# A change to a kernel

A Trainium2 kernel in raw Bass. Each change is traced through the code before it is run; then its result is given, and at the end why.

## The inputs

The reference program's inputs, by name, type and shape:

~~~text
x: float32 [2, 1024, 256]
ctx_1024: float32 [2, 77, 256]
mask_BxS2_bf0: bool [2, 77]
g_xattn: float32 [1]
g_ffn: float32 [1]
L0_xattn_wq: float32 [256, 256]
L0_xattn_bq: float32 [256]
L0_xattn_wk: float32 [256, 256]
L0_xattn_bk: float32 [256]
L0_xattn_wv: float32 [256, 256]
L0_xattn_bv: float32 [256]
L0_xattn_wo: float32 [256, 256]
L0_xattn_bo: float32 [256]
L0_ffn_Wr: float32 [256, 8]
L0_ffn_br: float32 [8]
L0_ffn_ln_g: float32 [256]
L0_ffn_ln_b: float32 [256]
L0_ffn_W1: float32 [8, 256, 1024]
L0_ffn_b1: float32 [8, 1024]
L0_ffn_W2: float32 [8, 1024, 256]
L0_ffn_b2: float32 [8, 256]
~~~

## The kernel

This version passes the check below. Parts that the changes do not touch are left out, as marked.

~~~python
from contextlib import ExitStack
import concourse.bass as bass
from concourse import mybir
F32 = mybir.dt.float32
F32R = mybir.dt.float32r
BF16 = mybir.dt.bfloat16
I32 = mybir.dt.int32
U8 = mybir.dt.uint8
ALU = mybir.AluOpType
ACT = mybir.ActivationFunctionType
AX = mybir.AxisListType
B, S, D = 2, 1024, 256
H, DH = 16, 16
LK = 77
E, F = 8, 1024
T = B * S
NT = T // 128
TPB = NT // B
NS = NT + E - 1
NC = 10
EA = 4
# ... lines 22 to 47 left out
def flamingo(nc, x, ctx_in, mask, g_x, g_f, wq, bq, wk, bk, wv, bv, wo, bo,
# ... lines 49 to 53 left out
    with ExitStack() as ctx:
        tiles_only = ExitStack()
        def sb(name, shape, dt=F32, to=ctx):
            return to.enter_context(nc.sbuf_tensor(name, shape, dt))
        def sbt(name, shape, dt=F32):
            return sb(name, shape, dt, tiles_only)
        def sem(name):
            return ctx.enter_context(nc.semaphore(name))
# ... lines 62 to 88 left out
        brb = sbt("brb", [128, E])
        wrs = sbt("wrs", [128, 2, E])
        gates_in = sbt("gates_in", [128, 4])
        gx, tg = gates_in[:, 0:2], gates_in[:, 2:4]
        maskr = sbt("maskr", [1, B * LK], U8)
        vm = sbt("vm", [128, 18])
        pois = sbt("pois", [128, NT])
        cz = sbt("cz", [128, 2 * B])
        vcol = sbt("vcol", [128, B])
        bias0 = sbt("bias0", [128, B, LK], BF16)
        mhalf = sbt("mhalf", [128, 1])
        identb = sbt("identb", [128, 128], BF16)
        upperb = sbt("upperb", [128, 128], BF16)
        onesb = sbt("onesb", [128, 128], BF16)
        st = sbt("st", [128, 4, 8])
        st2 = sbt("st2", [128, 4, 8])
        mv1 = sbt("mv1", [128, 4, 4])
        mv2 = sbt("mv2", [128, 4, 8])
        r2 = sbt("r2", [128, NT])
        QT = sbt("QT", [128, 2, 128])
        mx = sbt("mx", [128, 2, H])
        rden = sbt("rden", [128, 2, H])
        On = OnOT[:, 0:D]
        OT = OnOT[:, D:2 * D].rearrange("p (k n) -> p k n", k=2)
        xh = sbt("xh", [128, 2, D])
        Lb = sbt("Lb", [128, 2, 4, 4, E])
        Ls = sbt("Ls", [128, 2, 4, 4])
# ... lines 116 to 121 stand in the diff
        PTf = PT[:, 0, :, :].rearrange("p c n -> p (c n)")
        R = PTf.bitcast(BF16)[:, 0:3 * NT * 24].rearrange("p (i v s) -> p i v s", v=3, s=24)
        dsp = xh[:, :, :].rearrange("p n d -> p (n d)")
        at = {"W1": [W1s, 6 * 2048], "W2": [W2s, 6 * 2048]}
        def stage(w, n, parts=128):
            buf, lo = at[w]
            at[w][1] = lo + n
            return buf[0:parts, lo:lo + n]
# ... lines 130 to 138 left out
        KT = stage("W2", 2 * LK).rearrange("p (m k) -> p m k", m=2)
# ... lines 140 to 150 left out
        pS = ctx.enter_context(nc.psum_tensor("pS", [128, 4, 512], F32))
        pT = ctx.enter_context(nc.psum_tensor("pT", [128, 2, 512], F32))
        pA = ctx.enter_context(nc.psum_tensor("pA", [128, 512], F32))
# ... lines 154 to 162 left out
        EVENTS = [
            "pe_ctxT", "pe_valid", "pe_wT", "pe_bq", "pe_wr", "pe_vcol", "pe_xT", "pe_x2T", "pe_K", "pe_V", "pe_VB", "pe_Q", "pe_S",
            "pe_PT", "pe_PV", "pe_OT", "pe_pr", "pe_lg", "pe_rank", "pe_ids", "pe_b1", "pe_zT", "pe_h",
            "pe_y",
            "act_ctxT", "act_wT", "act_XX", "act_X2", "act_KT", "act_Q", "act_P", "act_PT", "act_OT", "act_tg",
# ... lines 168 to 174 stand in the diff
            "pool_Kbd", "pool_rp", "pool_r2",
        ]
        g = {n: sem(n) for n in EVENTS}
        lgc, lbc = bcol[:, 4:6], bcol[:, 6:8]
        bqc, bkc = bcol[:, 0:2], bcol[:, 2:4]
# ... lines 180 to 183 left out
        bank = {"A": pA[:, :], "B": pB[:, :], "S0": pS[:, 0, :], "S1": pS[:, 2, :], "T0": pT[:, 0, :],
                "T1": pT[:, 1, :]}
        pctx = pA[:, 0:320].rearrange("p (k n) -> p k n", k=2)[:, :, 0:B * LK]
        pairs = cv("pair").unsqueeze(2).broadcast_to([128, 2, LK])
# ... lines 188 to 192 left out
                    nth = nth_left if step % 2 else nth_high
                    nth[step, n - 1 - step] = len(nth) + 1
        cnt, cnt0 = pT[:, 1, 128 - E:128], pA[:, 96:96 + E]
# ... lines 196 to 202 stand in the diff
        base3 = w0[:, 64:192].rearrange("p (i e) -> p i e", e=E)
        cs = w0[:, 320:320 + (NS - EA) * E].rearrange("p (s e) -> p s e", e=E)
        emp = dsp[:, 224:224 + NS - EA]
        idt = dsp[:, 192:192 + NS - EA]
        ef = dsp[:, 96:96 + NS]
        fbu = dsp[:, 128:144]
        fb, fu, f128, ef8 = dsp[:, 128:136], dsp[:, 136:144], dsp[:, 144:152], dsp[:, 152:160]
        own_fbu = dsp[:, 256:256 + 2 * G0].rearrange("p (i v) -> p i v", v=2)
        key, late, key_in = dsp[:, 280:280 + G0], dsp[:, 296:296 + G0], dsp[:, 312:312 + G0]
        t16 = w0[:, 0:128].rearrange("p (e k) -> p e k", e=2 * E)
        sel_fbu = w0[:, 0:2 * E * G0].rearrange("p (i v e) -> p i v e", v=2, e=E)
# ... lines 214 to 216 left out
        ids_early = pT[:, 1, 0:2 * EA].rearrange("p (v s) -> p v s", v=2)
        ids = pT[:, 1, 160:232].rearrange("p (v s) -> p v s", v=3)
# ... lines 219 to 222 left out
        def ranked(grp):
            lo, hi = groups[grp]
            o = pT[:, 1, 128:128 + E * (hi - lo)] if grp else pA[:, 0:E * (hi - lo)]
# ... lines 226 to 228 left out
        def x2T_bank(i):
            return pT[:, 0, 0:256] if i == NT - 2 else pT[:, 0, 256:512]
# ... lines 231 to 246 left out
        zn = [rows_in[:, 0:D], rows_in[:, D:2 * D]]
        znf = [PTl[:, 1024:1024 + D], VBf[:, 512:512 + D]]
# ... lines 249 to 279 left out
        def _(e):
            def load_w(n):
                e.dma_start(wr4[n], w_nat[n].rearrange("(k p) d -> p k d", p=128)).then_inc(d[n], 16)
            def load_x(lo, hi):
                e.dma_start(xs[:, lo:hi, 0:D],
                            x_rows[128 * lo:128 * hi, :].rearrange("(t p) d -> p t d", p=128)).then_inc(d_x(lo), 16)
# ... lines 286 to 292 left out
            e.dma_start(maskr[:, :], mask.rearrange("b k -> (b k)").unsqueeze(0)).then_inc(d["mr"], 16)
# ... lines 294 to 317 left out
            e.wait_ge(g["dve_b96"], 10)
            e.wait_ge(g["act_b96"], 15)
            e.wait_ge(g["dve_VB"], 2)
            e.wait_ge(g["dve_bcol"], 1)
# ... lines 322 to 325 left out
            e.wait_ge(g["act_wT"], 4)
# ... lines 327 to 332 left out
            e.wait_ge(g["dve_gate"], NT // 4)
# ... lines 334 to 336 left out
        def _(e):
# ... lines 338 to 353 left out
            def factor2(i):
                j = i % 4
                e.wait_ge(g["dve_mv2"], i + 1)
                e.tensor_scalar(mv2[:, j, 5:6], xs[:, i, 257:258], 1.0 + EPS, EPS * EPS, ALU.mult, ALU.add).then_inc(
# ... lines 358 to 360 left out
            def store_rows(j):
                e.wait_ge(g["pool_r2"], 4 * j + 4)
                e.wait_ge(g["dve_gate"], j + 1)
# ... lines 364 to 366 left out
            def gather(s):
                if s >= NZ:
                    e.wait_ge(g["dve_y"], s - NZ + 1)
                e.indirect_dma_start(
                    zin[s % NZ][:, :], None, scratch_early if s < EA else scratch, bass.IndirectOffsetOnAxis(ap=idxg[:, s:s + 1], axis=0)
                ).then_inc(gsem[s % NZ], 16)
# ... lines 373 to 383 left out
            for lo, v, n in ((4, ln_g, "lng"), (6, ln_b, "lnb")):
                e.dma_start(brow[lo:lo + 2, :], v.rearrange("(k p) -> k p", p=128)).then_inc(d[n], 16)
            e.dma_start(bvr, bv.unsqueeze(0)).then_inc(d["bv"], 16)
# ... lines 387 to 393 left out
            for b in range(B):
                e.tensor_copy(vnat[:, b, :, 16:17],
                              vcol[0:LK, b:b + 1].unsqueeze(1).broadcast_to([LK, H, 1])).then_inc(g["pool_V"], 1)
            for n in range(NT):
# ... lines 398 to 400 left out
                if n == 0:
# ... lines 402 to 404 left out
                    e.tensor_scalar(bob[:, :], bob[:, :], tg[:, 0:1], None, ALU.mult).then_inc(g["pool_bo"], 1)
# ... lines 406 to 410 left out
                    e.tensor_copy(iotab[:, :], cv("iota128")).then_inc(g["pool_iota"], 1)
                    e.wait_ge(d["up"], 16)
                    e.tensor_copy(upperb[:, :], upper).then_inc(g["pool_up"], 1)
                if n == 3:
                    for m in range(2):
                        e.wait_ge(g["act_KT"], m + 1)
                        e.tensor_tensor(Kbd[:, 1, m, :].rearrange("p (j k) -> p j k", j=2),
                                        KT[:, m, :].unsqueeze(1).broadcast_to([128, 2, LK]), pairs,
                                        ALU.mult).then_inc(g["pool_Kbd"], 1)
# ... lines 420 to 424 left out
                    store_rows(n // 4 - 2)
            y, z = NT - 2, NT - 1
            store_rows(2)
# ... lines 428 to 436 stand in the diff
            gather(3)
            def slot(s):
                if s:
                    scatter(s - 1)
                if s == 1:
# ... lines 442 to 444 left out
                    gather(4)
                    e.wait_ge(g["dve_ohe"], 2)
                if 1 <= s and s + 4 < NS:
                    gather(s + 4)
# ... lines 449 to 463 left out
        def _(e):
            def copy_xT(i):
# ... lines 466 to 468 left out
                e.activation(XX[:, 0:2, :].rearrange("p k n -> p (k n)"), pA[:, 0:256], ACT.Copy).then_inc(
# ... lines 470 to 482 left out
            def query(i):
                for m in range(2):
                    e.wait_ge(g["pe_Q"], 2 * i + m + 1)
                    if i:
                        e.wait_ge(g["pe_S"], i)
                    e.activation(QT[:, m, :], (pA, bank["T0"])[m][:, 0:128], ACT.Identity,
                                 bias=bqc[:, m:m + 1]).then_inc(g["act_Q"], 1)
# ... lines 490 to 493 left out
            def copy_PT(i, grp):
                bk_ = bank[("T1", "T0", "T1")[grp]]
                e.wait_ge(g["pe_PT"], 3 * i + grp + 1)
                if i >= 2:
                    e.wait_ge(g["pe_PV"], i - 1)
# ... lines 499 to 504 left out
            def copy_OT(i):
# ... lines 506 to 508 left out
                e.activation(OT[:, :, :].rearrange("p k n -> p (k n)"), pA[:, 256:512],
                             ACT.Copy).then_inc(g["act_OT"], 1)
            def gate_exp(j):
                e.wait_ge(g["dve_L0"], j + 1)
                e.activation(Lb[:, j % 2, 2, :, :], Lb[:, j % 2, 0, :, :], ACT.Exp).then_inc(g["act_ge"], 1)
            def bias_high(step, c):
                r = b96_rows[step]
                if step:
                    e.wait_ge(g["dve_b96"], nth_left[step - 1, c])
                e.activation(b96[r, D * c:D * c + D], bst[r, D * c:D * c + D], ACT.Copy).then_inc(g["act_b96"], 1)
            e.dma_start(ident, consts[:, 0:128]).then_inc(d["id"], 16)
            e.dma_start(wr4["wq"], wq.rearrange("(k p) d -> p k d", p=128)).then_inc(d["wq"], 16)
            e.wait_ge(g["pe_ctxT"], 1)
            e.activation(ctxT, pctx, ACT.Copy).then_inc(g["act_ctxT"], 1)
            copy_wT(1, "wk", "T0")
# ... lines 524 to 534 stand in the diff
            e.activation(tg[:, :], gx[:, :], ACT.Tanh).then_inc(g["act_tg"], 1)
            copy_xT(1)
            e.wait_ge(g["pe_wT"], 4)
            e.wait_ge(g["act_tg"], 1)
            e.activation(wT["wo"][:, :, :].rearrange("p k d -> p (k d)"), bank["T0"], ACT.Copy,
                         scale=tg[:, 0:1]).then_inc(g["act_wT"], 1)
            for n in range(NT):
# ... lines 542 to 552 left out
                if n + 1 < NT:
                    query(n + 1)
# ... lines 555 to 567 left out
            def places(nth, o, onehot):
                e.wait_ge(g["dve_ohs"], nth)
# ... lines 570 to 593 left out
            def layer_in(s):
                e.wait_ge(g["pe_zT"], s + 1)
                if s >= 2:
# ... lines 597 to 603 stand in the diff
                if s in (0, EA):
                    e.wait_ge(g["dve_b1"], 1 + s // EA)
                e.wait_ge(g["pe_h"], 2 * s + 1)
# ... lines 607 to 610 left out
                for c in range(4):
                    e.activation(hA[2 * (s % 2)][:, c // 2, 128 * (c % 2):128 * (c % 2) + 128],
                                 pS[:, 2 * (s % 2), 128 * c:128 * c + 128], ACT.Relu,
                                 bias=b1s[:, c, s:s + 1]).then_inc(g["act_h"], 1)
            def high(s, n):
# ... lines 616 to 621 left out
                if s == 1:
                    e.wait_ge(g["pe_PV"], NT)
# ... lines 624 to 704 left out
        def _(e):
            own = Count()
            def stats1(i, other=iter(())):
                j = i % 4
                e.wait_ge(d_x(i), 16)
                e.bn_stats(st[:, j, 0:6], xs[:, i, 0:D]).then_inc(g["dve_own"], 1)
                t = own.up()
                next(other, None)
                e.wait_ge(g["dve_own"], t)
                e.bn_aggr(mv1[:, j, 0:2], st[:, j, 0:6]).then_inc(g["dve_mv1"], 1)
            def normed1(i):
# ... lines 716 to 718 left out
                e.tensor_scalar(xh[:, i % 2, :], xs[:, i, 0:D], mv1[:, i % 4, 0:1], mv1[:, i % 4, 3:4], ALU.subtract,
                                ALU.mult).then_inc(g["dve_xh"], 1)
            def mask_bias(b):
                e.tensor_scalar(scr[:, 80:157], valid[:, b, :], -1.0, 1.0, ALU.mult, ALU.add).then_inc(
                    g["dve_own"], 1)
                e.wait_ge(g["dve_own"], own.up())
                e.tensor_tensor(scr[:, 160:160 + LK], scr[:, 80:157], cv("causal"), ALU.max).then_inc(
                    g["dve_own"], 1)
                e.wait_ge(g["dve_own"], own.up())
                e.tensor_scalar(bias0[:, b, :], scr[:, 160:160 + LK], oma, None, ALU.mult).then_inc(
                    g["dve_bias0"], 1)
            def key_blocks(m):
                e.wait_ge(g["pe_K"], m + 1)
                e.scalar_tensor_tensor(out=Kbd[:, 0, m, :].rearrange("p (j k) -> p j k", j=2),
                                       in0=pS[:, 3 * m, 0:LK].unsqueeze(1).broadcast_to([128, 2, LK]),
                                       scalar=bkc[:, m:m + 1], in1=pairs, op0=ALU.add,
                                       op1=ALU.mult).then_inc(g["dve_Kbd"], 1)
# ... lines 736 to 748 left out
            def norm(i, between=lambda: None):
                o3 = pB[:, 0:272].rearrange("p (h w) -> p h w", h=H)
                r = rden[:, i % 2, :]
                e.wait_ge(g["pe_PV"], i + 1)
                e.tensor_scalar(r.unsqueeze(2), o3[:, :, 16:17], 1e-30, None, ALU.max).then_inc(g["dve_own"], 1)
# ... lines 754 to 760 left out
                e.tensor_tensor(On[:, :].rearrange("p (h d) -> p h d", h=H), o3[:, :, 0:16],
                                r.unsqueeze(2).broadcast_to([128, H, 16]), ALU.mult).then_inc(g["dve_On"], 1)
# ... lines 763 to 774 left out
            def logits(j):
# ... lines 776 to 779 left out
                e.tensor_tensor(Lb[:, j % 2, 0, :, :], logit_bank(4 * j),
                                r2[:, 4 * j:4 * j + 4].unsqueeze(2).broadcast_to([128, 4, E]), ALU.mult).then_inc(
                    g["dve_lg"], 1)
            def router(j):
# ... lines 784 to 786 left out
                e.wait_ge(g["dve_lg"], j + 1)
                e.tensor_tensor(L, L, brb[:, :].unsqueeze(1).broadcast_to([128, 4, E]), ALU.add).then_inc(
# ... lines 789 to 792 left out
                e.tensor_reduce(top, L, AX.X, ALU.max).then_inc(g["dve_own"], 1)
# ... lines 794 to 796 left out
                e.tensor_tensor(L, L, top.unsqueeze(2).broadcast_to([128, 4, E]), ALU.subtract).then_inc(g["dve_L0"], 1)
                yield
                e.wait_ge(g["dve_L0"], j + 1)
# ... lines 800 to 804 left out
                e.tensor_reduce(arg, C, AX.X, ALU.min).then_inc(g["dve_own"], 1)
# ... lines 806 to 808 left out
                e.tensor_tensor(oh[:, 4 * j:4 * j + 4, :], e8, arg.unsqueeze(2).broadcast_to([128, 4, E]),
                                ALU.is_equal).then_inc(g["dve_oh"], 1)
            def gate(j):
                den, rec = (Ls[:, j % 2, n, :] for n in (2, 3))
                e.wait_ge(g["act_ge"], j + 1)
                e.tensor_reduce(den, Lb[:, j % 2, 2, :, :], AX.X, ALU.add).then_inc(g["dve_own"], 1)
# ... lines 815 to 821 left out
                e.scalar_tensor_tensor(out=xs[:, 4 * j:4 * j + 4, 258:259], in0=rec.unsqueeze(2), scalar=tg[:, 1:2],
                                       in1=pois[:, 4 * j:4 * j + 4].unsqueeze(2), op0=ALU.mult, op1=ALU.add).then_inc(
                    g["dve_gate"], 1)
            def centre_router():
                e.wait_ge(g["pe_wr"], 1)
                for k in range(2):
                    e.scalar_tensor_tensor(out=wrs[:, k, :], in0=pB[:, 288:288 + E], scalar=-1.0 / D, in1=wrs[:, k, :],
                                           op0=ALU.mult, op1=ALU.add).then_inc(g["dve_wr"], 1)
            def bias_left(step, c):
                r = b96_rows[step]
                e.wait_ge(g["act_b96"], nth_high[step - 1, c])
                e.tensor_tensor(bst[r, D * c:D * c + D], bst[r, D * c:D * c + D], b96[r, D * c:D * c + D],
                                ALU.subtract).then_inc(g["dve_b96"], 1)
            def value_blocks():
                for grp, bk_ in ((1, "T1"), (0, "B")):
# ... lines 837 to 839 left out
                    e.tensor_tensor(
                        VB[:, :, 5 * grp:5 * grp + 5, :],
                        bank[bk_][:, 0:510].rearrange("p (c b w) -> p b c w", c=5, b=B),
                        bmask.rearrange("p (c w) -> p c w", c=NC)[:, 5 * grp:5 * grp + 5, :].unsqueeze(1).broadcast_to(
                            [128, B, 5, 51]), ALU.mult).then_inc(g["dve_VB"], 1)
            def poison():
                for b in range(B):
# ... lines 847 to 851 left out
                    e.scalar_tensor_tensor(out=seen, in0=cv("causal"), scalar=1.0, in1=valid[:, b, :],
                                           op0=ALU.is_lt, op1=ALU.mult).then_inc(g["dve_own"], 1)
# ... lines 854 to 856 left out
                    e.tensor_reduce(cz[:, 2 * b:2 * b + 1], seen, AX.X, ALU.add).then_inc(g["dve_own"], 1)
# ... lines 858 to 872 left out
                for b in range(B):
                    for first in range(2):
                        lo, hi = (TPB * b, TPB * b + 1) if first else (TPB * b + 1, TPB * b + TPB)
                        c = 2 * b + 1 - first
                        e.tensor_scalar(pois[:, lo:hi], cz[:, c:c + 1].broadcast_to([128, hi - lo]), 0.0, None,
                                        ALU.mult).then_inc(g["dve_pois"], 1)
# ... lines 879 to 888 stand in the diff
                s_ = s128[:, 0:G0]
                first = oh[:, 0:G0, :]
                e.wait_ge(g["pe_rank"], 1)
                e.tensor_tensor(rk3, ranked(0), first, ALU.mult).then_inc(g["dve_own"], 1)
                t_rk3 = own.up()
                e.tensor_scalar(f128, cnt0, -63.5, ROUND, ALU.add, ALU.add).then_inc(g["dve_taken"], 1)
                yield
                e.wait_ge(g["dve_taken"], 1)
                e.tensor_scalar(f128, f128, ROUND, None, ALU.subtract).then_inc(g["dve_own"], 1)
# ... lines 898 to 900 left out
                e.tensor_reduce(rk, rk3, AX.X, ALU.add).then_inc(g["dve_own"], 1)
# ... lines 902 to 904 left out
                e.tensor_tensor(t16, f128.unsqueeze(1).broadcast_to([128, 2 * E, E]), cst_sums, ALU.mult).then_inc(
# ... lines 906 to 908 left out
                e.tensor_scalar(s_, rk, -63.5, ROUND, ALU.add, ALU.add).then_inc(g["dve_own"], 1)
# ... lines 910 to 912 left out
                e.tensor_reduce(fbu, t16, AX.X, ALU.add).then_inc(g["dve_own"], 1)
                t_fbu = own.up()
                e.wait_ge(g["dve_own"], t_s)
                e.tensor_scalar(s_, s_, ROUND, None, ALU.subtract).then_inc(g["dve_own"], 1)
# ... lines 917 to 919 left out
                e.tensor_scalar(fbu, fbu, 128.0 * EA, None, ALU.min).then_inc(g["dve_own"], 1)
                t_fbu = own.up()
                e.wait_ge(g["dve_own"], t_s)
                e.tensor_tensor(row_of[:, 0:G0], rk, s_, ALU.subtract).then_inc(g["dve_rank"], 1)
                yield
                e.wait_ge(g["dve_own"], t_fbu)
                e.tensor_tensor(sel_fbu, first.unsqueeze(2).broadcast_to([128, G0, 2, E]),
                                fbu.rearrange("p (v e) -> p v e", v=2).unsqueeze(1).broadcast_to([128, G0, 2, E]),
                                ALU.mult).then_inc(g["dve_own"], 1)
# ... lines 929 to 931 left out
                e.tensor_reduce(own_fbu, sel_fbu, AX.X, ALU.add).then_inc(g["dve_own"], 1)
# ... lines 933 to 935 left out
                e.tensor_tensor(key, s_, own_fbu[:, :, 0], ALU.add).then_inc(g["dve_own"], 1)
                t = own.up()
                e.tensor_tensor(ef8, fu, fb, ALU.subtract).then_inc(g["dve_own"], 1)
# ... lines 939 to 941 left out
                e.tensor_tensor(late, key, own_fbu[:, :, 1], ALU.is_ge).then_inc(g["dve_own"], 1)
# ... lines 943 to 950 left out
                e.tensor_tensor(Re[:, :, 2, :], key_in.unsqueeze(2).broadcast_to([128, G0, EA]),
                                kk[:, 0:EA].unsqueeze(1).broadcast_to([128, G0, EA]), ALU.is_equal).then_inc(
                    g["dve_ohs"], 1)
                e.scalar_tensor_tensor(out=s_, in0=late, scalar=-LATE, in1=s_, op0=ALU.mult, op1=ALU.add).then_inc(
# ... lines 955 to 957 left out
                e.wait_ge(g["dve_ohs"], 1)
                e.tensor_tensor(Re[:, :, 1, :], Re[:, :, 2, :],
                                cv("t1")[:, 0:G0].unsqueeze(2).broadcast_to([128, G0, EA]), ALU.mult).then_inc(
# ... lines 961 to 963 left out
                e.tensor_tensor(cs_early, fu.unsqueeze(1).broadcast_to([128, EA, E]),
                                kk[:, 0:EA].unsqueeze(2).broadcast_to([128, EA, E]), ALU.is_le).then_inc(
                    g["dve_own"], 1)
                e.wait_ge(g["dve_own"], own.up())
                e.tensor_reduce(ef[:, 0:EA], cs_early, AX.X, ALU.add).then_inc(g["dve_own"], 1)
                slots_known(0, EA)
            def slots_known(lo, hi):
                e.wait_ge(g["dve_own"], own.up())
                e.tensor_scalar(slot_e[:, lo:hi], ef[:, lo:hi], float(E - 1), None, ALU.min)
                e.tensor_scalar(ef[:, lo:hi], ef[:, lo:hi], float(E - 1), None, ALU.min).then_inc(g["dve_own"], 1)
# ... lines 974 to 977 left out
                e.tensor_tensor(slot_new[:, one:hi], ef[:, one:hi], ef[:, one - 1:hi - 1], ALU.not_equal).then_inc(
                    g["dve_slot"], 1)
                if lo == 0:
                    e.tensor_scalar(ohe[:, lo:hi], ef[:, lo:hi], cv("p32"), None, ALU.is_equal).then_inc(
                        g["dve_ohe"], 1)
            def late_dispatch():
                lo, hi = groups[1]
# ... lines 985 to 989 left out
                e.tensor_scalar(pc, cnt, 63.5, ROUND, ALU.add, ALU.add).then_inc(g["dve_own"], 1)
                t_pc = own.up()
                e.tensor_tensor(rk3, ranked(1), oh[:, lo:hi, :], ALU.mult).then_inc(g["dve_own"], 1)
# ... lines 993 to 1000 left out
                e.tensor_reduce(rk, rk3, AX.X, ALU.add).then_inc(g["dve_own"], 1)
# ... lines 1002 to 1004 left out
                e.tensor_tensor(t16, pc.unsqueeze(1).broadcast_to([128, 2 * E, E]), cst_sums, ALU.mult).then_inc(
# ... lines 1006 to 1008 left out
                e.tensor_scalar(s_, rk, -63.5, ROUND, ALU.add, ALU.add).then_inc(g["dve_own"], 1)
# ... lines 1010 to 1012 left out
                e.tensor_reduce(fbu, t16, AX.X, ALU.add).then_inc(g["dve_own"], 1)
                t_16 = own.up()
                e.wait_ge(g["dve_own"], t_s)
                e.tensor_scalar(s_, s_, ROUND + LATE, None, ALU.subtract).then_inc(g["dve_own"], 1)
# ... lines 1017 to 1022 left out
                e.tensor_copy(ends, fu).then_inc(g["dve_own"], 1)
                own.up()
                e.wait_ge(g["dve_own"], t_s)
                e.scalar_tensor_tensor(out=row_of[:, lo:hi], in0=rk, scalar=-LATE, in1=s_, op0=ALU.add,
                                       op1=ALU.subtract).then_inc(g["dve_rank"], 1)
                yield
                e.wait_ge(g["dve_own"], t_b)
                e.tensor_tensor(base3, oh[:, :, :], base.unsqueeze(1).broadcast_to([128, NT, E]), ALU.mult).then_inc(
# ... lines 1031 to 1034 left out
                e.tensor_reduce(pos, base3, AX.X, ALU.add).then_inc(g["dve_own"], 1)
# ... lines 1036 to 1038 left out
                e.tensor_tensor(s128, s128, pos, ALU.add).then_inc(g["dve_own"], 1)
# ... lines 1040 to 1042 left out
                for hf, (i0, i1) in enumerate(HALVES):
                    e.tensor_tensor(ohs_half[hf], s128[:, i0:i1].unsqueeze(2).broadcast_to([128, i1 - i0, 24]),
                                    kk.unsqueeze(1).broadcast_to([128, i1 - i0, 24]), ALU.is_equal).then_inc(
                        g["dve_ohs"], 1)
                yield
                for hf, (i0, i1) in enumerate(HALVES):
                    e.wait_ge(g["dve_ohs"], hf + 2)
                    e.tensor_tensor(R[:, i0:i1, 1, :], ohs_half[hf],
                                    cv("t1")[:, i0:i1].unsqueeze(2).broadcast_to([128, i1 - i0, 24]),
                                    ALU.mult).then_inc(g["dve_R1"], 1)
                row_hots(1)
                yield
                e.tensor_tensor(cs, ends.unsqueeze(1).broadcast_to([128, NL, E]),
                                kk[:, 0:NL].unsqueeze(2).broadcast_to([128, NL, E]), ALU.is_le).then_inc(
                    g["dve_own"], 1)
                e.wait_ge(g["dve_own"], own.up())
                e.tensor_reduce(ef[:, EA:NS], cs, AX.X, ALU.add).then_inc(g["dve_own"], 1)
# ... lines 1060 to 1062 left out
                e.tensor_copy(idt, ids[:, 1, 0:NL]).then_inc(g["dve_own"], 1)
                e.wait_ge(g["dve_own"], own.up())
                e.tensor_tensor(idxg[:, EA:NS], idt, ids[:, 0, 0:NL], ALU.add).then_inc(g["dve_idxg"], 1)
                e.tensor_scalar(emp, ids[:, 2, 0:NL], 0.5, 8192.0, ALU.is_lt, ALU.mult).then_inc(g["dve_own"], 1)
                e.wait_ge(g["dve_own"], own.up())
                e.tensor_tensor(emp, emp, ids[:, 0, 0:NL], ALU.add).then_inc(g["dve_own"], 1)
                e.wait_ge(g["dve_own"], own.up())
                e.tensor_tensor(idxs[:, EA:NS], emp, idt, ALU.add).then_inc(g["dve_idxs"], 1)
                e.tensor_scalar(ohe[:, EA:NS], ef[:, EA:NS], cv("p32"), None, ALU.is_equal).then_inc(g["dve_ohe"], 1)
# ... lines 1072 to 1076 left out
            e.tensor_scalar(vrow[:, :], maskr[:, :], -1.0, 1.0, ALU.mult, ALU.add).then_inc(g["dve_vrow"], 1)
# ... lines 1078 to 1080 left out
            e.tensor_reduce(nb, valid[:, :, :], AX.X, ALU.add).then_inc(g["dve_own"], 1)
# ... lines 1082 to 1084 left out
            e.tensor_tensor(CV.rearrange("p k b n -> p k (b n)"), pctx,
                            v2.unsqueeze(1).broadcast_to([128, 2, B * LK]), ALU.mult).then_inc(g["dve_CV"], 1)
            e.wait_ge(g["dve_own"], t_nb)
            e.tensor_scalar(nbc, nb, 1.0, None, ALU.max).then_inc(g["dve_own"], 1)
            t_nbc = own.up()
            e.wait_ge(g["dve_CV"], 1)
            e.tensor_reduce(csum.rearrange("p (k b) -> p k b", k=2), CV, AX.X, ALU.add).then_inc(g["dve_own"], 1)
# ... lines 1092 to 1095 left out
            e.tensor_scalar(KI, valid[:, :, :], -1.0, 1.0, ALU.mult, ALU.add).then_inc(g["dve_own"], 1)
            own.up()
            e.wait_ge(g["dve_own"], t_rn)
            e.tensor_tensor(cmean.rearrange("p (k b) -> p k b", k=2), csum.rearrange("p (k b) -> p k b", k=2),
                            rn.unsqueeze(1).broadcast_to([128, 2, B]), ALU.mult).then_inc(g["dve_own"], 1)
            t_mean = own.up()
            e.tensor_tensor(nall, nb[:, 0:1], nb[:, 1:2], ALU.add).then_inc(g["dve_own"], 1)
# ... lines 1103 to 1105 left out
            for k in range(2):
                for b in range(B):
                    e.scalar_tensor_tensor(out=CV[:, k, b, :], in0=KI[:, b, :],
                                           scalar=cmean[:, 2 * k + b:2 * k + b + 1], in1=CV[:, k, b, :],
                                           op0=ALU.mult, op1=ALU.add).then_inc(g["dve_ck"], 1)
            e.wait_ge(g["dve_own"], t_all)
            e.tensor_scalar(aall, nall, 0.0, None, ALU.is_equal).then_inc(g["dve_own"], 1)
            t_a = own.up()
            e.wait_ge(g["pe_bq"], 1)
            e.tensor_copy(bcol[:, :], pS[:, 2, 0:8]).then_inc(g["dve_bcol"], 1)
            e.wait_ge(g["pe_vcol"], 1)
            e.wait_ge(g["dve_own"], t_a)
            e.tensor_scalar(vcol[0:LK, :], pB[0:LK, 32:96].rearrange("p (b n) -> p b n", b=B)[:, :, 0], aall[0:LK, :],
# ... lines 1119 to 1130 stand in the diff
            def step(part):
                next(part, None)
            nothing = iter(())
            poisoned = poison()
            for n in range(NT):
# ... lines 1136 to 1166 left out
                if n == 0:
# ... lines 1168 to 1170 left out
                    for b in range(B):
                        e.tensor_scalar(
                            vnat[:, b, :, 0:16], pB[0:LK, 256 * b:256 * b + 256].rearrange("p (h d) -> p h d", h=H),
                            vcol[0:LK, b:b + 1], None, ALU.mult).then_inc(g["dve_V"], 1)
# ... lines 1175 to 1196 left out
                if n == 2:
                    e.wait_ge(g["pe_PV"], n)
                    centre_router()
                if n % 4 == 2 and n >= 6:
                    e.wait_ge(g["pe_PV"], n)
# ... lines 1202 to 1209 left out
                e.tensor_copy(idt[:, 0:EA], ids_early[:, 1, :]).then_inc(g["dve_own"], 1)
# ... lines 1211 to 1256 left out
            def low(s, n):
                hi, lo = (halves(v[n]) for v in hT[s % 2])
                e.wait_ge(g["act_hT"], 2 * s + n + 1)
                e.tensor_tensor(lo, hA[2 * (s % 2) + n], hi, ALU.subtract).then_inc(g["dve_hT"], 1)
            def layer_in(s):
                zi = zin[s % NZ]
                e.wait_ge(gsem[s % NZ], 16 * (s // NZ + 1))
                if s >= 2:
                    e.wait_ge(g["pe_zT"], s - 1)
                e.tensor_scalar(zn[s % 2][:, :], zi[:, 0:D], zi[:, 256:257], zi[:, 259:260], ALU.subtract,
                                ALU.mult).then_inc(g["dve_z"], 1)
            def out_rows_of(s):
# ... lines 1269 to 1272 left out
                e.scalar_tensor_tensor(out=yo[s % 2][:, :], in0=pB[:, 0:256], scalar=zi[:, 258:259],
                                       in1=zi[:, 0:D], op0=ALU.mult, op1=ALU.add).then_inc(g["dve_y"], 1)
            def early_biases():
                e.wait_ge(g["pe_b1"], 1)
                e.tensor_copy(b1s[:, :, 0:EA], pT[:, 1, 64:64 + 8 * EA].rearrange("p (c s) -> p c s", c=8)).then_inc(
                    g["dve_b1"], 1)
            def late_biases():
                e.wait_ge(g["pe_b1"], 2)
                e.tensor_copy(b1s[:, :, EA:NS], pT[:, 1, 256:256 + 8 * NL].rearrange("p (c s) -> p c s", c=8)).then_inc(
# ... lines 1282 to 1284 left out
            early_biases()
            layer_in(0)
            e.tensor_reduce(st[:, 1, :], oh[:, 0:G0, :].rearrange("p i e -> p e i"), AX.X, ALU.add).then_inc(
# ... lines 1288 to 1293 stand in the diff
            for _ in router(3):
                pass
            load_new(1)
# ... lines 1297 to 1354 left out
        def _(e):
            def warm(n, o):
                for _ in range(n):
                    e.matmul(o.rearrange("p (a b) -> p a b", a=4), onesb[:, :],
                             onesb[:, :].unsqueeze(1).broadcast_to([128, 4, 128]), start=True, stop=True)
            def transpose(o, i):
                n = i.shape[0]
                return e.transpose(o, i, ident[0:n, 0:n])
# ... lines 1363 to 1371 left out
            def transpose_x(i):
                e.wait_ge(g["dve_xh"], i + 1)
                transpose(pA[:, 0:128], xh[:, i % 2, 0:128])
                transpose(pA[:, 128:256], xh[:, i % 2, 128:256]).then_inc(g["pe_xT"], 1)
            def transpose_x2(i):
# ... lines 1377 to 1380 left out
                elif i == NT - 1:
                    e.wait_ge(g["act_X2"], i)
# ... lines 1383 to 1386 left out
            def query(i):
                e.wait_ge(g["act_XX"], i + 1)
                for m in range(2):
                    o = (pA, bank["T0"])[m][:, 0:128]
                    if m == 1 and i == 1:
                        e.wait_ge(g["act_wT"], 4)
                    if m == 1 and i >= 2:
                        e.wait_ge(g["act_PT"], 3 * (i - 2) + 2)
                    if m == 1 and i >= 3:
                        transpose_x2(i - 3)
                    for k in range(2):
                        t = e.matmul(o, wT["wq"][:, k, 128 * m:128 * m + 128], XX[:, k, :], start=(k == 0),
                                     stop=(k == 1))
                    t.then_inc(g["pe_Q"], 1)
            def scores(i):
# ... lines 1402 to 1405 left out
                if first:
                    if b:
                        e.wait_ge(g["pool_Kbd"], 2)
# ... lines 1409 to 1414 stand in the diff
                        rows = slice(32 * r, 32 * r + 32)
                        t = e.matmul(pS[:, r, 154 * m:154 * m + 154], QT[rows, m, :], Kbd[rows, b, m, :],
                                     start=(m == 0), stop=(m == 1 and not first), skip_group_check=True)
                if first:
                    for r in range(4):
                        t = e.matmul(pS[:, r, 0:308].rearrange("p (h k) -> p h k", h=4), identb[:, :],
                                     bias0[:, b, :].unsqueeze(1).broadcast_to([128, 4, LK]), start=False, stop=True,
                                     skip_group_check=True)
                t.then_inc(g["pe_S"], 1)
            def transpose_P(i, grp):
                bk_ = ("T1", "T0", "T1")[grp]
                chunks = range(4 * grp, min(4 * grp + 4, NC))
                if grp == 0:
# ... lines 1428 to 1430 left out
                    else:
                        e.wait_ge(g["act_wT"], 3)
                elif grp == 1:
                    e.wait_ge(g["act_P"], 2 * i + 2)
                    if i >= 2:
                        e.wait_ge(g["act_X2"], i - 1)
# ... lines 1437 to 1445 left out
            def attend(i, chunks):
# ... lines 1447 to 1458 left out
                if c == NC - 1:
                    t.then_inc(g["pe_PV"], 1)
            def transpose_O(i):
# ... lines 1462 to 1464 left out
                elif i == NT - 2:
                    e.wait_ge(g["dve_taken"], 1)
                transpose(pA[:, 256:384], On[:, 0:128])
                transpose(pA[:, 384:512], On[:, 128:256]).then_inc(g["pe_OT"], 1)
            def project(i):
                e.wait_ge(g["act_OT"], i + 1)
                if i == 0:
                    e.wait_ge(g["act_wT"], 4)
# ... lines 1473 to 1484 left out
            def route(i):
                e.wait_ge(g["act_X2"], i + 1)
# ... lines 1487 to 1490 left out
                if i % 4 == 0 and i:
                    e.wait_ge(g["dve_lg"], i // 4)
# ... lines 1493 to 1496 left out
            def ranks(grp):
                lo, hi = groups[grp]
                e.wait_ge(g["dve_oh"], hi // 4)
                if grp == 0:
                    e.wait_ge(g["act_OT"], NT - 2)
# ... lines 1502 to 1511 left out
            def counts(grp):
                e.wait_ge(g["dve_oh"], groups[grp][1] // 4)
# ... lines 1514 to 1516 left out
                if grp == 0:
                    n = 1 + groups[1][1] - groups[1][0]
                    e.wait_ge(g["dve_ohsum"], 1)
# ... lines 1520 to 1539 left out
            warm(WARM[0], pS[:, 3, :])
            e.wait_ge(d["ctx"], 16)
            e.wait_ge(d["id"], 16)
            for b in range(B):
                for k in range(2):
                    t = transpose(pA[:, 160 * k + LK * b:160 * k + LK * b + LK], ctxs[0:LK, b, 128 * k:128 * k + 128])
            t.then_inc(g["pe_ctxT"], 1)
            e.wait_ge(g["dve_ones32"], 1)
            e.wait_ge(g["dve_vrow"], 1)
            e.matmul(pB[:, 128:128 + B * LK], ones32[0:1, :], vrow[:, :], start=True, stop=True).then_inc(
                g["pe_valid"], 1)
# ... lines 1551 to 1577 stand in the diff
                if n == 0:
                    e.wait_ge(g["act_Q"], 1)
                if n + 1 < NT:
                    transpose_x(n + 1)
# ... lines 1582 to 1589 left out
                if n == 0:
                    weight("wo", "T0")
                    e.wait_ge(g["act_wT"], 3)
# ... lines 1593 to 1608 left out
                if n + 1 < NT:
                    query(n + 1)
# ... lines 1611 to 1616 left out
                transpose_P(n, 0)
                if n:
                    attend(n - 1, range(NC // 2, NC))
# ... lines 1620 to 1633 stand in the diff
                    for i in range(*HALVES[hf]):
                        t = e.matmul(ids, ohr[:, i, :], R[:, i, :, :], start=(i == 0), stop=(i == NT - 1))
                t.then_inc(g["pe_ids"], 1)
            def biases(part):
                lo, hi, at_ = ((0, EA, 64), (EA, NS, 256))[part]
                n = hi - lo
                e.wait_ge(g["dve_ohe"], part + 1)
                for c in range(8):
                    t = e.matmul(pT[:, 1, at_ + n * c:at_ + n * c + n], b96[:, 128 * c:128 * c + 128], ohe[:, lo:hi],
# ... lines 1643 to 1654 left out
            biases(0)
            warm(WARM[2], pS[:, 3, :])
            transpose_x2(z)
# ... lines 1658 to 1668 stand in the diff
                    e.wait_ge(g["act_W1"], 4 + s if n else 3 + s)
                    e.wait_ge(g["dve_W1"], 3 * s - 1 + n)
                if s >= 2:
# ... lines 1672 to 1675 left out
                for c in range(4):
                    for k in range(2):
                        t = e.matmul(pS[:, 2 * (s % 2) + n, 128 * c:128 * c + 128],
                                     W1c[k][n][:, 128 * c:128 * c + 128], znf[s % 2][:, 128 * k:128 * k + 128],
                                     start=(k == 0), stop=(k == 1))
                t.then_inc(g["pe_h"], 1)
            def output(s):
# ... lines 1683 to 1685 left out
                else:
                    e.wait_ge(g["dve_lg"], 4)
                e.matmul(o, ohe[:, s:s + 1].broadcast_to([128, 128]), b96[:, F:F + D], start=True, stop=False)
# ... lines 1689 to 1702 left out
                    t.then_inc(g["pe_y"], 1)
            transpose_z(0)
            route(z)
# ... lines 1706 to 1714 stand in the diff
                    hidden(s + 1, 0)
                    hidden(s + 1, 1)
                if s == 1:
# ... lines 1718 to 1780 left out
~~~

## The check

Each version is built for the chip and then run in the instruction-level simulator with its race detector on. The run must end, and the outputs must be finite and agree with the reference within bounds. A version can fail by a data race, a semaphore race, a deadlock, NaN or inf, wrong values, a read of memory that it has not written, or a refusal by the build. The simulator fills memory that was never written with NaN and refuses most reads of bytes that still belong to an earlier tile.

## Change 1, to the kernel above

~~~diff
--- before.py
+++ after.py
@@ -116,6 +116,7 @@
         oh = sbt("oh", [128, NT, E], BF16)
         oh_sum = st[:, 0, 0:4].bitcast(BF16)
         iotab = sbt("iotab", [128, 128], BF16)
+        row_of = sbt("row_of", [128, NT], BF16)
         Re = sbt("Re", [128, NT - 4, 3, EA], BF16)
         ohr = Pb[:, 0, :].bitcast(BF16)[:, 0:NT * 128].rearrange("p (i r) -> p i r", r=128)
         w0 = wT["wq"][:, :, :].rearrange("p k d -> p (k d)")
@@ -168,7 +169,7 @@
             "act_ge", "act_b96", "act_R0", "act_zn", "act_W1", "act_W2h", "act_h", "act_hT",
             "dve_own", "dve_ones", "dve_ones32", "dve_wr", "dve_bst", "dve_vrow", "dve_valid", "dve_CV", "dve_ck", "dve_bcol", "dve_vcol", "dve_mv1",
             "dve_xh", "dve_Kbd", "dve_bias0", "dve_Sm", "dve_V", "dve_VB", "dve_pois", "dve_On", "dve_x2", "dve_mv2",
-            "dve_lg", "dve_taken", "dve_oh", "dve_ohsum", "dve_L0", "dve_gate", "dve_b96", "dve_rank", "dve_ohr", "dve_ohs",
+            "dve_lg", "dve_taken", "dve_oh", "dve_ohsum", "dve_zn", "dve_L0", "dve_gate", "dve_b96", "dve_rank", "dve_ohr", "dve_ohs",
             "dve_R1", "dve_idxg", "dve_slot", "dve_ohe", "dve_idxs", "dve_b1", "dve_W1", "dve_W2l", "dve_h", "dve_hT",
             "dve_z", "dve_y",
             "pool_own", "pool_r1", "pool_id", "pool_V", "pool_bo", "pool_xb", "pool_iota", "pool_up",
@@ -196,7 +197,6 @@
         G0 = NT - 4
         groups = ((0, NT - 4), (NT - 4, NT))
         s128 = dsp[:, 64:80]
-        row_of = dsp[:, 160:160 + NT]
         pc, base, ends, pos = dsp[:, 0:8], dsp[:, 16:24], dsp[:, 8:16], dsp[:, 32:48]
         kk = cv("k128")
         t8 = w0[:, 0:64].rearrange("p (e k) -> p e k", e=E)
@@ -428,9 +428,9 @@
             e.wait_ge(d_early, 16 * (NT // 4 - 1))
             e.wait_ge(g["dve_idxg"], 1)
             gather(0)
+            gather(1)
             root2(y)
             root2(z)
-            gather(1)
             factor2(y)
             factor2(z)
             gather(2)
@@ -524,11 +524,11 @@
             copy_wT(2, "wq", "T1")
             copy_xT(0)
             e.wait_ge(g["dve_bcol"], 1)
+            e.wait_ge(g["pe_K"], 1)
+            e.activation(KT[:, 0, :], pS[:, 0, LK:2 * LK], ACT.Identity, bias=bkc[:, 0:1]).then_inc(g["act_KT"], 1)
+            e.wait_ge(g["pe_K"], 2)
+            e.activation(KT[:, 1, :], pS[:, 3, LK:2 * LK], ACT.Identity, bias=bkc[:, 1:2]).then_inc(g["act_KT"], 1)
             query(0)
-            e.wait_ge(g["dve_Kbd"], 1)
-            e.activation(KT[:, 0, :], pS[:, 0, LK:2 * LK], ACT.Identity, bias=bkc[:, 0:1]).then_inc(g["act_KT"], 1)
-            e.wait_ge(g["dve_Kbd"], 2)
-            e.activation(KT[:, 1, :], pS[:, 3, LK:2 * LK], ACT.Identity, bias=bkc[:, 1:2]).then_inc(g["act_KT"], 1)
             copy_wT(3, "wv", "T1")
             e.wait_ge(d["gx"], 16)
             e.wait_ge(d["gf"], 16)
@@ -597,7 +597,7 @@
                     e.wait_ge(g["pe_h"], 2 * (s - 2) + 2)
                 else:
                     e.wait_ge(g["pe_PV"], NT)
-                for k in range(2):
+                for k in range(2 if s else 1):
                     e.activation(znf[s % 2][:, 128 * k:128 * k + 128], pA[:, 128 * k:128 * k + 128], ACT.Identity,
                                  scale=lgc[:, k:k + 1], bias=lbc[:, k:k + 1]).then_inc(g["act_zn"], 1)
             def relu(s):
@@ -879,10 +879,11 @@
                     yield
             def row_hots(grp):
                 lo, hi = groups[grp]
+                n = hi - lo
                 e.wait_ge(g["dve_rank"], grp + 1)
-                for i in range(lo, hi):
-                    e.tensor_scalar(ohr[:, i, :], iotab[:, :], row_of[:, i:i + 1], None, ALU.is_equal).then_inc(
-                        g["dve_ohr"], 1)
+                e.tensor_tensor(ohr[:, lo:hi, :], iotab[:, :].unsqueeze(1).broadcast_to([128, n, 128]),
+                                row_of[:, lo:hi].unsqueeze(2).broadcast_to([128, n, 128]), ALU.is_equal).then_inc(
+                    g["dve_ohr"], 1)
             def early_dispatch():
                 rk = dsp[:, 80:80 + G0]
                 rk3 = w0[:, 192:192 + E * G0].rearrange("p (i e) -> p i e", e=E)
@@ -1119,12 +1120,12 @@
                             None, ALU.add).then_inc(g["dve_vcol"], 1)
             e.tensor_scalar(oma, aall, -NEG, NEG, ALU.mult, ALU.add).then_inc(g["dve_own"], 1)
             t_oma = own.up()
+            stats1(1)
             e.wait_ge(d["cst"], 16)
+            e.wait_ge(g["dve_bcol"], 1)
+            key_blocks(0)
             e.wait_ge(g["dve_own"], t_oma)
             mask_bias(0)
-            stats1(1)
-            e.wait_ge(g["dve_bcol"], 1)
-            key_blocks(0)
             key_blocks(1)
             normed1(1)
             t_max = {}
@@ -1288,6 +1289,10 @@
                 g["dve_own"], 1)
             e.wait_ge(g["dve_own"], own.up())
             e.tensor_copy(oh_sum, st[:, 1, :]).then_inc(g["dve_ohsum"], 1)
+            e.wait_ge(g["pe_zT"], 1)
+            e.wait_ge(g["pe_PV"], NT)
+            e.tensor_scalar(znf[0][:, 128:256], pA[:, 128:256], lgc[:, 1:2], lbc[:, 1:2], ALU.mult,
+                            ALU.add).then_inc(g["dve_zn"], 1)
             e.wait_ge(g["dve_slot"], 1)
             r0 = expert(0)
             logits(3)
@@ -1409,6 +1414,7 @@
                     else:
                         e.wait_ge(g["pool_id"], 1)
                         e.wait_ge(g["act_KT"], 2)
+                        e.wait_ge(g["dve_Kbd"], 2)
                     e.wait_ge(g["dve_bias0"], b + 1)
                 for m in range(2):
                     for r in range(4):
@@ -1551,27 +1557,26 @@
             warm(WARM[1], pS[:, 3, :])
             weight("wk", "T0")
             weight("wq", "T1")
+            warm(1, pS[:, 3, :])
+            e.wait_ge(g["dve_CV"], 1)
+            transpose_x(0)
             e.wait_ge(g["dve_valid"], 1)
             for b in range(B):
                 t = e.matmul(pB[0:LK, 32 + 32 * b:33 + 32 * b], vrow[:, LK * b:LK * b + LK], ones32[0:1, 0:1],
                              start=True, stop=True, skip_group_check=True)
             t.then_inc(g["pe_vcol"], 1)
-            warm(1, pS[:, 3, :])
-            e.wait_ge(g["dve_CV"], 1)
-            transpose_x(0)
-            warm(1, pS[:, 3, :])
             for n in ("bq", "bk", "lng", "lnb"):
                 e.wait_ge(d[n], 16)
             transpose(pS[:, 2, 0:8], brow).then_inc(g["pe_bq"], 1)
-            warm(1, pS[:, 3, :])
-            e.wait_ge(g["act_wT"], 2)
-            query(0)
+            e.wait_ge(g["act_wT"], 1)
             e.wait_ge(g["dve_ck"], 4)
             for m in range(2):
                 for k in range(2):
                     t = e.matmul(pS[:, 3 * m, 0:B * LK], wT["wk"][:, k, 128 * m:128 * m + 128],
                                  CV[:, k, :, :].rearrange("p b n -> p (b n)"), start=(k == 0), stop=(k == 1))
                 t.then_inc(g["pe_K"], 1)
+            e.wait_ge(g["act_wT"], 2)
+            query(0)
             weight("wv", "T1")
             for n in range(NT):
                 scores(n)
@@ -1620,14 +1625,14 @@
             y, z = NT - 2, NT - 1
             def early_ids():
                 e.wait_ge(g["act_PT"], 3 * NT)
-                e.wait_ge(g["dve_ohr"], G0)
+                e.wait_ge(g["dve_ohr"], 1)
                 e.wait_ge(g["act_R0"], 1)
                 e.wait_ge(g["dve_R1"], 1)
                 for i in range(G0):
                     t = e.matmul(ids_early, ohr[:, i, :], Re[:, i, 0:2, :], start=(i == 0), stop=(i == G0 - 1))
                 t.then_inc(g["pe_ids"], 1)
             def late_ids():
-                e.wait_ge(g["dve_ohr"], NT)
+                e.wait_ge(g["dve_ohr"], 2)
                 for hf in range(2):
                     e.wait_ge(g["act_R0"], hf + 2)
                     e.wait_ge(g["dve_R1"], hf + 2)
@@ -1658,11 +1663,17 @@
             route(y)
             def transpose_z(s):
                 e.wait_ge(g["dve_z"], s + 1)
-                e.wait_ge(g["act_zn"], 2 * s) if s else e.wait_ge(g["act_OT"], NT)
+                if s == 0:
+                    e.wait_ge(g["act_OT"], NT)
+                else:
+                    e.wait_ge(g["act_zn"], 2 * s - 1)
+                    e.wait_ge(g["dve_zn"], 1)
                 transpose(pA[:, 0:128], zn[s % 2][:, 0:128])
                 transpose(pA[:, 128:256], zn[s % 2][:, 128:256]).then_inc(g["pe_zT"], 1)
             def hidden(s, n):
-                e.wait_ge(g["act_zn"], 2 * s + 2)
+                e.wait_ge(g["act_zn"], 2 * s + 1)
+                if s == 0:
+                    e.wait_ge(g["dve_zn"], 1)
                 if s == 0:
                     e.wait_ge(g["act_W1"], 2 * n + 2)
                 else:
@@ -1706,9 +1717,9 @@
             counts(0)
             warm(WARM[3], pS[:, 3, :])
             hidden(0, 0)
+            transpose_z(1)
             counts(1)
             ranks(1)
-            transpose_z(1)
             hidden(0, 1)
             def slot(s):
                 if s + 1 < NS:
~~~

### Trace

1. The hunks, in order.
 - `row_of` becomes its own BF16 tile [128, 16], 32 bytes per partition. Its view in `dsp` goes.
 - `dve_zn` is a new semaphore.
 - Pool: `gather(1)` moves ahead of `root2(y)`.
 - ACT: the two `KT` copies, from `pS` banks 0 and 3, move ahead of `query(0)` and wait on `pe_K` instead of `dve_Kbd`.
 - ACT `layer_in(0)` writes only half k=0 of `znf[0]`.
 - `row_hots` becomes one `tensor_tensor` per group.
 - DVE: `stats1(1)` and `key_blocks(0)` move ahead of `mask_bias(0)`.
 - DVE: half k=1 of `znf[0]` is computed from `pA[:, 128:256]`.
 - PE: `scores` gains `dve_Kbd >= 2`. The prologue is reordered, with K before `query(0)` and some warms gone.
 - PE: the `dve_ohr` waits become 1 and 2. The `act_zn` counts change, and `transpose_z(1)` moves ahead of `counts(1)`.

2. `row_of` precision. The early write is `rk - s_`, with `s_` a multiple of 128 taken from `rk`. The late write is `(rk - LATE) - s_`, with LATE also subtracted inside `s_`. Both give a row from 0 to 127. VectorE computes in fp32 and the cast comes last; BF16 holds these integers exactly, as it does those of `iotab`. Both slices, 0:12 and 12:16, are written before `dve_rank` 1 and 2, which `row_hots` awaits. This closes.

3. `row_hots` shapes. For group 0 n=12, so output and both inputs are [128, 12, 128]. For group 1 n=4. The increments total 1 and then 2, matching `early_ids` (1) and `late_ids` (2). Step-0 broadcasts of SBUF inputs in the free dimensions are legal, and both inputs are BF16 over 128 partitions. This closes.

4. Could the PE prologue deadlock? `transpose_x(0)` waits on `dve_CV`. Then come the vcol matmuls after `dve_valid`, the `brow` transpose (`pe_bq`), and K after `act_wT >= 1` and `dve_ck >= 4`. On DVE the four `dve_ck` increments precede `e.wait_ge(g["pe_bq"], 1)` and `pe_vcol`, and PE issues both of those before K. ACT copies wk (1), wq (2) and xT(0), then waits on `dve_bcol` and `pe_K`, with no need of `query(0)`. PE reaches `query(0)` after `act_wT >= 2`, and ACT's `query(0)` follows the KT copies. No cycle appears. `wk` is complete at count 1, and T1 is rewritten by `weight("wv", "T1")` only after count 2.

5. `scores(0)` overwrites all four `pS` banks. Formerly `act_KT >= 2` implied `dve_Kbd >= 2`, because ACT itself waited on it. That implication is gone, but the new `e.wait_ge(g["dve_Kbd"], 2)` restores it for PE's write and its read of `Kbd`. This part closes.

6. What did ACT's removed wait also do? K for m=0 writes `pS[:, 0, 0:154]` and increments `pe_K` to 1. DVE's `key_blocks(0)` waits on `pe_K >= 1` and reads `pS[:, 0, 0:LK]`, columns 0 to 76. ACT now waits on `pe_K >= 1` and reads `pS[:, 0, LK:2 * LK]`, columns 77 to 153. Both reads lie in one 2 KiB bank and cover all four quadrants.
 Formerly ACT started after `dve_Kbd >= 1`, so the reads were serial. Now one increment releases both. The other ACT wait, `dve_bcol >= 1`, comes from a DVE instruction earlier than `key_blocks(0)`, so it orders nothing here.
 For m=1, bank 3, DVE is delayed by `mask_bias(0)`, but no semaphore separates the pair there either.
 The Trainium skill's PSUM page says two different engines on one bank and quadrant at once raise a collision, ScalarE read against VectorE read included, even at disjoint columns. No printed line orders this pair.

7. The `znf[0]` split, by the same test. ACT waits on `pe_zT >= 1` and `pe_PV >= NT`, then reads `pA[:, 0:128]`. DVE waits on the same two and reads `pA[:, 128:256]`. `pA` is one bank of 512 fp32. Nothing orders ACT's read against DVE's, so the unordered bank pairing recurs. The written halves of `znf[0]` are disjoint, and the scalars `lgc` and `lbc` are both fp32, so the instruction itself is legal.

8. Counts of `act_zn`: layer 0 gives 1 and each later one gives 2, so the total after s is 2s+1. `hidden(s)` waits on 2s+1, and `transpose_z(s)` on 2s-1 plus `dve_zn >= 1`. For s=1 that is 1, for s=2 it is 3, and for the last, s=22, it is 43 (45 for its `hidden`). These hold. PE's later write of `pA` is ordered after both readers.

9. Could `dve_zn` deadlock? DVE waits on `pe_zT >= 1` after incrementing `dve_ohsum`. PE's `transpose_z(0)` needs `dve_z >= 1`, from DVE's earlier `layer_in(0)`, and `act_OT`; `counts(0)` needs `dve_ohsum`, already issued. No cycle.

10. `transpose_z(1)` before `counts(1)` needs `dve_z >= 2`. The lines placing DVE's `layer_in(1)` relative to `late_dispatch` are left out, so this stays open. `gather(1)` still follows `dve_idxg >= 1`; any aliasing of `zin[1]` is not printed.

11. DVE reorder: `stats1(1)` increments and waits within the `own` count, `t_oma` is still awaited before `mask_bias(0)`, and `d["cst"]` is awaited before `key_blocks(0)` reads `pairs`. This closes.

12. Weighing. Dtypes, counts and PE ordering hold on the printed lines. The fault met first is step 6: ACT and DVE reads of `pS` bank 0 released by one `pe_K` increment, a pairing that step 7 repeats in `pA`. The forecast is a PSUM bank conflict reported as a data race. The doubt is whether the detector counts two reads of disjoint columns as a conflict, as the chip does.

Verdict before the run: it fails with a data race (chance of passing: 42 in 100).

### Result

The version failed with a data race.

~~~text
PsumBankConflict: PSUM bank conflict (core 0): Activation READ(pS) and the earlier DVE READ(pS) both use PSUM bank 0, partitions 0-31, and nothing orders them: the earlier instruction is DVE instruction #27 and engine Activation is only synchronized with DVE instructions through #22.
Prior Instruction I-3285 : DVE TensorScalarPtr wait:S[pe_K]>=1 out=[dt.float32@Kbd_set:[[616, 128], [1, 154]]] in=[dt.float32@pS_set:[[2048, 128], [0, 2], [1, 77]], dt.float32@bcol_set+2:[[8, 128], [1, 1]], dt.float32@cst_set+128:[[513, 128], [1, 2], [0, 77]]] op0=AluOpType.add reverse0=False op1=AluOpType.mult reverse1=False apply_transpose=False is_tensor_scalar_addr=False is_scalar_tensor_tensor=True is_tensor_tensor_scan=False negate_second_output=False  update:S[dve_Kbd]++1
Current Instruction I-639 : ACT Activation wait:S[pe_K]>=1 out=[dt.float32@W2s_set+14898:[[16384, 128], [1, 77]]] in=[dt.float32@pS_set+77:[[2048, 128], [1, 77]], dt.float32@bcol_set+2:[[8, 128], [1, 1]], 1, 0] func=ActivationFunctionType.Identity  update:S[act_KT]++1
~~~

## Trying a fix

Step 6 found it. ACT I-639, reading `pS_set+77`, is synchronized only through DVE #22, while `key_blocks(0)` is #27, I-3285. Both wait on `pe_K` 1. ACT must await `dve_Kbd` for both banks; step 7's `pA` pair needs `dve_zn` likewise.

~~~diff
--- before.py
+++ after.py
@@ -525,7 +525,7 @@
             copy_xT(0)
             e.wait_ge(g["dve_bcol"], 1)
-            e.wait_ge(g["pe_K"], 1)
+            e.wait_ge(g["dve_Kbd"], 1)
             e.activation(KT[:, 0, :], pS[:, 0, LK:2 * LK], ACT.Identity, bias=bkc[:, 0:1]).then_inc(g["act_KT"], 1)
-            e.wait_ge(g["pe_K"], 2)
+            e.wait_ge(g["dve_Kbd"], 2)
             e.activation(KT[:, 1, :], pS[:, 3, LK:2 * LK], ACT.Identity, bias=bkc[:, 1:2]).then_inc(g["act_KT"], 1)
             query(0)
@@ -598,4 +598,5 @@
                 else:
                     e.wait_ge(g["pe_PV"], NT)
+                    e.wait_ge(g["dve_zn"], 1)
                 for k in range(2 if s else 1):
                     e.activation(znf[s % 2][:, 128 * k:128 * k + 128], pA[:, 128 * k:128 * k + 128], ACT.Identity,
~~~

Each ACT read now follows the DVE read of its bank. `key_blocks` needs K, which PE issues before `query(0)`, so no cycle forms. ACT's `pe_zT` wait already implies DVE's `layer_in(0)`, after which DVE reaches the `dve_zn` producer without any later ACT result. The remaining risk is a hidden fault from the earlier `gather(1)` or from `transpose_z(1)` ahead of `counts(1)`, whose DVE order is not printed. Passing is more likely than not. Chance of passing: 75 in 100.

The patched version passed the check.

The run confirms that with the `dve_Kbd` and `dve_zn` waits no conflict is reported, and that neither closes a cycle; the patched version was not run on a chip. The patch cures the fault and gives up the overlap of the paired reads. The `dve_zn` wait was not tested alone: no message named the `pA` pair. In `scores`, `e.wait_ge(g["dve_Kbd"], 2)` is implied again by `act_KT`.

## Why change 1 failed

The rule comes from the Trainium skill's PSUM page: two engines on one bank and quadrant need an order, even for two reads of disjoint columns. Before the change, ACT's waits on `dve_Kbd` protected these reads. Results on a chip could be wrong: the page measured ScalarE-read against VectorE-read raising the collision, mostly with wrong data.

The trace in hindsight. Step 6 decided it, and it holds. Recounted: n is 12 and 4, NS is 23, and the `act_zn` waits for s=22 are 43 and 45.

Step 12's doubt is settled: the checker does count two reads of disjoint columns. Step 7's pair was not named, since the first run stopped before it; the patched version orders it with `dve_zn`.

Step 2 rests on the left-out values of ROUND and LATE. Step 10 stayed open on left-out lines; the patched version keeps both moves and passed, so neither `transpose_z(1)` nor `gather(1)` caused a fault that the check reports.

To carry over. When a wait on another engine's completion is moved to the common producer's semaphore, check whether it also kept two engines' PSUM accesses in one bank and quadrant apart, reads of disjoint columns included. Check the same when one engine's read of a bank is split between two engines, as in step 7.
